# A change to a kernel

A Trainium2 kernel in Tile for eight cores. Each change is traced through the code before it is run; then its result is given, and at the end why.

## The reference

~~~python
import numpy as np
import jax
import jax.numpy as jnp
def _softmax(x, axis=-1):
    return jax.nn.softmax(x, axis=axis)
def _gelu(x):
    return jax.nn.gelu(x, approximate=True)
def _silu(x):
    return jax.nn.silu(x)
def _sigmoid(x):
    return jax.nn.sigmoid(x)
def _layernorm(x, axis=-1, eps=1e-05):
    m = jnp.mean(x, axis=axis, keepdims=True)
    v = jnp.var(x, axis=axis, keepdims=True)
    return (x - m) / jnp.sqrt(v + eps)
def _scatter_add(tgt, idx, src, axis=0):
    return tgt.at[idx].add(src)
def _segment_sum(src, seg, n):
    return jax.ops.segment_sum(src, seg, n)
kernel_name = 'mk_adj_resnorm_d1_adj_r2_5ab0a3'
def setup_float32(seed: int=0):
    np.random.seed(seed)
    _w = jnp.asarray
    def _rec_inputs():
        import jax
        import jax.numpy as jnp
        _gk = jax.random.key(0)
        x = -0.0002928 + 1 * jax.random.normal(jax.random.fold_in(_gk, 1), (8192, 256), jnp.float32)
        _a = jax.random.bernoulli(jax.random.fold_in(_gk, 2), 0.00195312, (8192, 8192))
        _a = jnp.logical_or(_a, jnp.swapaxes(_a, -1, -2))
        _a = jnp.logical_or(_a, jnp.eye(8192, dtype=bool))
        _af = _a.astype(jnp.float32)
        _af = _af * jax.random.uniform(jax.random.fold_in(_gk, 3), (8192, 8192), jnp.float32, 0.05, 1)
        adj = _af
        return (x, adj)
    x, adj = _rec_inputs()
    def _L0_gnn_setup():
        import jax, jax.numpy as jnp
        import numpy as np
        EPS = 1e-08
        key = jax.random.key(0)
        k1, k2, k3, k4 = jax.random.split(key, 4)
        N, IN, OUT = (4096, 256, 256)
        x = jax.random.normal(k1, (N, IN), dtype=jnp.float32)
        adj = jax.random.uniform(k2, (N, N), dtype=jnp.float32)
        W = jax.random.normal(k3, (OUT, IN), dtype=jnp.float32) * (1.0 / np.sqrt(IN))
        b = jax.random.normal(k4, (OUT,), dtype=jnp.float32) * 0.01
        return {'x': x, 'adj': adj, 'W': W, 'b': b}
    _L0_gnn_all = _L0_gnn_setup()
    _L0_gnn_in = {k: v for k, v in _L0_gnn_all.items() if k in ('W', 'b')}
    del _L0_gnn_all
    return {'x': x, 'adj': adj, 'L0_gnn_W': _L0_gnn_in['W'], 'L0_gnn_b': _L0_gnn_in['b']}
def reference_float32(x, adj, L0_gnn_W, L0_gnn_b):
    import jax
    import jax.numpy as jnp
    def _L0_gnn_ref(x, adj, W, b):
        import jax, jax.numpy as jnp
        import numpy as np
        EPS = 1e-08
        deg = adj.sum(axis=1)
        dis = (deg + EPS) ** (-0.5)
        a_norm = dis[:, None] * adj * dis[None, :]
        h = a_norm @ x
        return h @ W.T + b
    x = _layernorm(x + _L0_gnn_ref(x, adj, L0_gnn_W, L0_gnn_b), axis=-1)
    return x
_drawn_inputs = setup_float32
def setup_float32(seed=0):
    import zlib
    import numpy as np
    out = dict(_drawn_inputs(seed))
    spreads = {}
    factors = {'L0_gnn_b': 6.272}
    for name, (base, spread) in spreads.items():
        noise = np.random.default_rng([zlib.crc32(name.encode()), seed]).standard_normal(out[name].shape)
        drawn = base * np.exp(spread * noise) if base else spread * noise
        out[name] = jnp.asarray(drawn.astype(out[name].dtype))
    for name, factor in factors.items():
        out[name] = (out[name] * factor).astype(out[name].dtype)
    return out
def setup_inputs():
    return {k: jnp.asarray(v).astype(jnp.bfloat16) for k, v in setup_float32(0).items()}
def reference(**inputs):
    out = reference_float32(**{k: v.astype(jnp.float32) for k, v in inputs.items()})
    return jax.tree.map(lambda v: v.astype(jnp.bfloat16), out)
~~~

## The kernel

This version passes the check below.

~~~python
from concourse import mybir
import concourse.bass as bass
from concourse.libnrt import PhysicalAddress, get_dma_mask_from_physical, logical_to_physical_core_id
from concourse.masks import make_identity
F32 = mybir.dt.float32
BF16 = mybir.dt.bfloat16
ACT = mybir.ActivationFunctionType
ALU = mybir.AluOpType
ENG = mybir.EngineType
NB = 5
class Op:
    def __init__(self, eng, dur, fn, deps, prio):
        self.eng, self.dur, self.fn, self.deps, self.prio = eng, dur, fn, deps, prio
        self.end = None
class Plan:
    LAT = {"DMA": 1.9, "NET": 0.1, "SP": 0.0}
    def __init__(self):
        self.ops = []
    def op(self, eng, dur, fn, deps=(), prio=5):
        o = Op(eng, dur, fn, [d for d in deps if d is not None], prio)
        self.ops.append(o)
        return o
    def ready(self, o):
        return max([d.end + (0.02 if d.eng == o.eng else self.LAT.get(d.eng, 0.12)) for d in o.deps], default=0.0)
    def run(self):
        free, left = {}, list(self.ops)
        while left:
            best = {}
            for n, o in enumerate(left):
                if any(d.end is None for d in o.deps):
                    continue
                best.setdefault(o.eng, []).append((self.ready(o), o.prio, n, o))
            pick = None
            for eng, cands in best.items():
                t = max(free.get(eng, 0.0), min(c[0] for c in cands))
                c = min((c for c in cands if c[0] <= t), key=lambda c: (c[1], c[2]))
                if pick is None or t < pick[0]:
                    pick = (t, c[3])
            t, o = pick
            o.start, o.end = t, t + o.dur
            free[o.eng] = t if o.eng == "NET" else o.end
            left.remove(o)
            if o.fn is not None:
                o.fn()
def input_shard_spec():
    return {"adj": (("core_a", "core_b", "hbm"), None)}
def kernel(tc, ins, outs):
    nc = tc.nc
    x, adj, W, b = ins["x"], ins["adj"], ins["L0_gnn_W"], ins["L0_gnn_b"]
    out = outs[0]
    pid = nc.sync.partition_id()
    adj_v = adj[:, :].rearrange("(k b r s) (q f) -> k b s q r f", k=8, b=2, r=32, s=2, q=4)
    x_v = x[:, :].rearrange("(q h k b c s) d -> k h b q c (s d)", q=4, h=2, k=8, b=2, c=32, s=2)
    out_k = out[:, :].rearrange("(R k n) d -> k R (n d)", R=8, k=8)
    out_own = out[:, :].rearrange("(R k b r s) d -> R k b s r d", R=8, k=8, b=2, r=32, s=2)
    land = nc.dram_tensor("land", [8192, 256], BF16)
    land_k = land[:, :].rearrange("(R k n) d -> k R (n d)", R=8, k=8)
    land_rows = land[:, :].rearrange("(R k b r s) d -> R k b s r d", R=8, k=8, b=2, r=32, s=2)
    with (
        tc.sbuf_pool(name="const", bufs=1) as const,
        tc.sbuf_pool(name="big", bufs=1) as big,
        tc.sbuf_pool(name="stage", bufs=NB) as stage,
        tc.sbuf_pool(name="small", bufs=2) as small,
        tc.sbuf_pool(name="work", bufs=2) as work,
        tc.psum_pool(name="acc", bufs=1) as accp,
        tc.psum_pool(name="ps", bufs=1) as ps,
        tc.psum_pool(name="po", bufs=2) as po,
    ):
        AT = [big.tile([128, 32, 128, 2], BF16, name=f"AT{k}") for k in range(8)]
        X = [big.tile([128, 2, 2, 512], BF16, name=f"X{k}") for k in range(8)]
        ev = [small.tile([128, 32], F32, name=f"ev{k}", bufs=1) for k in range(8)]
        for k in range(8):
            nc.gpsimd.memset(ev[k][:], 0.0)
        srow = [small.tile([128, 32], F32, name=f"srow{k}", bufs=1) for k in range(8)]
        for k in range(8):
            nc.gpsimd.memset(srow[k][:], 0.0)
        S = [[small.tile([128, 128], F32, name=f"S{i}{e}", bufs=1) for e in range(2)] for i in range(2)]
        for i in range(2):
            for e in range(2):
                nc.gpsimd.memset(S[i][e][:], 0.0)
        mps = ps.tile([128, 512], F32, name="mps")
        bank_of = [(0, 0), (0, 1), (1, 0), (1, 1), (2, 0), (2, 1), (3, 0), (4, 0)]
        last_in = [1, 3, 5, 6, 7]
        banks = [accp.tile([128, 2, 2, 128], F32, name=f"acc{g}") for g in range(5)]
        acc = [banks[g][:, e] for g, e in bank_of]
        mine = [const.tile([128, 256], BF16, name=f"mine{k}") for k in range(8)]
        xown = const.tile([128, 8, 256], BF16, name="xown")
        bias = const.tile([128, 256], BF16, name="bias")
        wsb = const.tile([128, 2, 256], BF16, name="wsb")
        WT = const.tile([128, 2, 256], BF16, name="WT")
        disown = const.tile([128, 8], F32, name="disown")
        def split(ap):
            return ap.rearrange("(q c) f -> q c f", q=4)
        zero = const.tile([128, 512], BF16, name="zero")
        nc.vector.memset(zero[:], 0.0)
        epsd = const.tile([128, 1], F32, name="epsd")
        nc.vector.memset(epsd[:], 1e-8)
        epsl = const.tile([128, 1], F32, name="epsl")
        nc.vector.memset(epsl[:], 1e-5)
        first = const.tile([128, 1], F32, name="first")
        nc.scalar.activation(first[:], epsl[:], ACT.Sqrt)
        ones = const.tile([128, 1], F32, name="ones")
        nc.vector.memset(ones[:], 1.0)
        identb = const.tile([128, 128], BF16, name="identb")
        make_identity(nc, identb[:])
        identf = const.tile([128, 128], F32, name="identf")
        make_identity(nc, identf[:])
        Q = const.tile([128, 32], F32, name="Q")
        nc.vector.tensor_reduce(
            Q[:], identf[:].rearrange("p (q r) -> p r q", q=4), axis=mybir.AxisListType.X, op=ALU.add
        )
        Mq = const.tile([128, 4], F32, name="Mq")
        nc.vector.tensor_reduce(
            Mq[:], identf[:, 0:32].rearrange("p (q e) -> p q e", q=4), axis=mybir.AxisListType.X, op=ALU.add
        )
        Ma = const.tile([128, 8], F32, name="Ma")
        nc.vector.tensor_reduce(
            Ma[:], identf[:, 0:32].rearrange("p (q e) -> p e q", q=4), axis=mybir.AxisListType.X, op=ALU.add
        )
        with tc.collective(
            replica_groups=[list(range(8))], shared_outs=[e[0:32] for e in ev] + [land[:, :]], sems=16
        ) as cc:
            sems = cc.sems
            T = {}
            plan = Plan()
            op = plan.op
            def load_slice(k, a):
                T[k, a] = stage.tile([128, 2048], BF16, name="T")
                nc.sync.dma_start(out=T[k, a][:], in_=adj_v[k, a // 2, a % 2])
            def load_x(k, h, b_):
                nc.sync.dma_start(out=X[k][:, h, b_], in_=x_v[k, h, b_])
            def transpose(k, a):
                nc.vector.transpose(
                    AT[k][:, :, 32 * a : 32 * a + 32, :].rearrange("p m i s -> p m (i s)").bitcast(F32),
                    T[k, a][:].bitcast(F32).rearrange("p (m c) -> p m c", c=32),
                )
            def sum_act(k, a, lo, hi, e):
                junk = work.tile([128, 2048], BF16, name="junk", bufs=1)
                nc.scalar.activation(
                    junk[:, lo:hi], T[k, a][:, lo:hi], ACT.Copy,
                    accum_out=S[k % 2][e][:, a : a + 1],
                )
            def sum_vec(eng, k, a, lo, hi, e):
                eng.tensor_reduce(
                    S[k % 2][e][:, a : a + 1], T[k, a][:, lo:hi], axis=mybir.AxisListType.X, op=ALU.add
                )
            def dr(k):
                return mps[:, 64 + 32 * k : 96 + 32 * k]
            def deg(k):
                for e in range(2):
                    nc.tensor.matmul(dr(k), lhsT=S[k % 2][e][:], rhs=Q[:], start=e == 0, stop=e == 1)
            def power(k):
                nc.scalar.activation(srow[k][0:4, :], dr(k)[0:4, :], ACT.Sqrt, bias=epsd[0:4, :])
            def bcast(k):
                inc = cc.remote_dma_broadcast_einops(
                    ev[k][0:32].rearrange_multi_partition("(R g) f -> R g f", g=4),
                    srow[k][0:4, :],
                    remote_sem=sems[k],
                    repeat="R p f -> S R p f",
                )
                cc.wait_inc(sems[k], inc, acquire=[ev[k][0:32]])
            exs = {}
            def expand(k):
                exs[k] = small.tile([128, 4, 32], F32, name="ex", bufs=2)
                nc.vector.tensor_tensor(
                    exs[k][:],
                    ev[k][:].unsqueeze(1).broadcast_to([128, 4, 32]),
                    Mq[:].unsqueeze(2).broadcast_to([128, 4, 32]),
                    op=ALU.mult,
                )
            def dmat(k):
                nc.tensor.matmul(
                    mps[:, 8 * k : 8 * k + 8], lhsT=exs[k][:].rearrange("p q r -> p (q r)"), rhs=Ma[:],
                    start=True, stop=True,
                )
            def scale(eng, k, h, a):
                v = X[k][:, h, a // 2, 256 * (a % 2) : 256 * (a % 2) + 256]
                d = Dsb[:, k, 4 * h + a : 4 * h + a + 1]
                if eng == "ACT":
                    nc.scalar.activation(v, v, ACT.Copy, scale=d)
                else:
                    nc.vector.tensor_scalar_mul(v, v, d)
            Dsb = const.tile([128, 8, 8], F32, name="Dsb")
            def d_copy(k):
                nc.vector.reciprocal(Dsb[:, k], mps[:, 8 * k : 8 * k + 8])
            def own_expand(k):
                exs["o", k] = small.tile([128, 4, 32], F32, name="exo", bufs=2)
                nc.gpsimd.tensor_tensor(
                    exs["o", k][:],
                    srow[k][:].unsqueeze(1).broadcast_to([128, 4, 32]),
                    Ma[:, 0:4].unsqueeze(2).broadcast_to([128, 4, 32]),
                    op=ALU.mult,
                )
            def own_mat(k):
                nc.tensor.matmul(
                    mps[:, 320 + k : 321 + k], lhsT=exs["o", k][:].rearrange("p q r -> p (q r)"), rhs=ones[:],
                    start=True, stop=True,
                )
            def mm(j, i, h, stop):
                for t in range(4):
                    b_, s = t // 2, t % 2
                    for half in range(2):
                        lo = 256 * s + 128 * half
                        nc.tensor.matmul(
                            acc[i][:, half],
                            lhsT=X[j][:, h, b_, lo : lo + 128],
                            rhs=AT[i][:, 16 * h + 2 * j + b_, :, s],
                            start=False,
                            stop=stop and t == 3 and half == 1,
                        )
            fin = {}
            def f_copy(k):
                hT = fin["h", k] = work.tile([128, 2, 128], BF16, name="hT")
                nc.scalar.copy(hT[:].rearrange("p h r -> p (h r)"), acc[k][:].rearrange("p h r -> p (h r)"))
            def f_mat(k):
                o = fin["o", k] = po.tile([128, 256], F32, name="o")
                for h in range(2):
                    nc.tensor.matmul(
                        o[:], lhsT=fin["h", k][:, h, :], rhs=WT[:, h, :], start=h == 0, stop=h == 1
                    )
            def f_norm(k):
                o = fin["o", k]
                y = work.tile([128, 256], F32, name="y")
                nc.vector.scalar_tensor_tensor(
                    y[:], o[:], disown[:, k : k + 1], xown[:, k, :], op0=ALU.mult, op1=ALU.add
                )
                st = work.tile([128, 6], F32, name="st")
                nc.vector.bn_stats(st[:], y[:])
                mv = work.tile([128, 2], F32, name="mv")
                nc.vector.bn_aggr(mv[:], st[:])
                rs = work.tile([128, 1], F32, name="rs")
                sd = work.tile([128, 1], F32, name="sd")
                nc.scalar.activation(sd[:], mv[:, 1:2], ACT.Sqrt, bias=epsl[:])
                nc.vector.reciprocal(rs[:], sd[:])
                nc.vector.tensor_scalar(
                    mine[k][:], y[:], mv[:, 0:1], rs[:], op0=ALU.subtract, op1=ALU.mult
                )
            def zero_banks():
                for bank in banks:
                    nc.tensor.matmul(
                        bank[:].rearrange("p e h r -> p (e h r)"), lhsT=zero[:, 0:128], rhs=zero[:],
                        start=True, stop=False,
                    )
            def w_transpose(h, t):
                wps = po.tile([128, 128], BF16, name="wps", tag="o")
                nc.tensor.transpose(wps[:], wsb[:, t, 128 * h : 128 * h + 128], identb[:])
                nc.vector.tensor_copy(WT[:, h, 128 * t : 128 * t + 128], wps[:])
            def load_own(a):
                xo = x[:, :].rearrange("(R n) d -> R n d", R=8)[bass.ds(pid, 1)]
                xo = xo.rearrange("o (k b r s) d -> o b s r k d", k=8, b=2, r=32, s=2)
                nc.sync.dma_start(out=xown[32 * a : 32 * a + 32], in_=xo[0, a // 2, a % 2])
            def dma(ns, fn, deps=()):
                return op("DMA", ns, None, [op("SP", 0.57, fn, deps)])
            V, A, P, E = "DVE", "ACT", "POOL", "PE"
            zb = op(E, 2.2, zero_banks, prio=0)
            L, tr, sm, dg, bc, sc, un, oe, om = {}, {}, {}, {}, {}, {}, {}, {}, {}
            done_units = {}
            order = [(k, a) for k in range(8) for a in range(4)]
            for k in range(8):
                for a in range(4):
                    n = 4 * k + a
                    free = []
                    if n >= NB:
                        old = order[n - NB]
                        free = [tr[old]] + sm[old]
                    L[k, a] = dma(1.59, lambda k=k, a=a: load_slice(k, a), free)
                    tr[k, a] = op(V, 1.14, lambda k=k, a=a: transpose(k, a), [L[k, a]], prio=5)
                    gone = [dg[k - 2]] if k >= 2 else []
                    if a < 3:
                        sm[k, a] = [op(A, 1.91, lambda k=k, a=a: sum_act(k, a, 0, 2048, 0), [L[k, a]] + gone, prio=5)]
                    else:
                        sm[k, a] = [
                            op(A, 1.06, lambda k=k, a=a: sum_act(k, a, 0, 1024, 0), [L[k, a]] + gone, prio=0),
                            op(V, 1.14, lambda k=k, a=a: sum_vec(nc.vector, k, a, 1024, 2048, 1), [L[k, a]] + gone, prio=0),
                        ]
                xl = {
                    (h, b_): dma(0.4, lambda k=k, h=h, b_=b_: load_x(k, h, b_)) for h in range(2) for b_ in range(2)
                }
                dg[k] = op(E, 0.3, lambda k=k: deg(k), sum([sm[k, a] for a in range(4)], []) + [zb], prio=0)
                pw = op(A, 0.17, lambda k=k: power(k), [dg[k]], prio=-1)
                bc[k] = op("NET", 1.7, None, [op(P, 0.1, lambda k=k: bcast(k), [pw], prio=-1)])
                oe[k] = op(P, 0.4, lambda k=k: own_expand(k), [pw] + ([om[k - 2]] if k >= 2 else []))
                om[k] = op(E, 0.2, lambda k=k: own_mat(k), [oe[k]], prio=1)
                ex = op(V, 0.2, lambda k=k: expand(k), [bc[k]], prio=-1)
                dm = op(E, 0.2, lambda k=k: dmat(k), [ex], prio=0)
                dcp = op(V, 0.12, lambda k=k: d_copy(k), [dm], prio=-1)
                for h in range(2):
                    for a in range(4):
                        eng, dur = (A, 0.31) if h == 1 and a < 3 else (V, 0.2)
                        sc[k, h, a] = op(
                            eng, dur, lambda eng=eng, k=k, h=h, a=a: scale(eng, k, h, a), [dcp, xl[h, a // 2]], prio=1
                        )
                todo = [(j, k) for j in range(k)] + [(k, i) for i in range(k + 1)]
                for j, i in todo:
                    for h in range(2):
                        late = j >= 6
                        prio = (100 + 10 * i + j) if late else 10 + max(i, j)
                        deps = [sc[j, h, a] for a in range(4)] + [tr[i, a] for a in range(4)]
                        last = j == 7 and h == 1
                        if last:
                            need = [i] if i not in last_in or i > 5 else [i, i - 1]
                            deps += [u for (jj, ii, hh), u in un.items() if ii in need]
                        un[j, i, h] = op(
                            E, 0.53, lambda j=j, i=i, h=h, s=last and i in last_in: mm(j, i, h, s), deps, prio
                        )
            wl = dma(0.4, lambda: nc.sync.dma_start(out=wsb[:], in_=W[:, :].rearrange("(t p) d -> p t d", p=128)))
            bl = dma(0.3, lambda: nc.sync.dma_start(out=bias[:], in_=b[:].partition_broadcast(128)))
            xo = [dma(0.5, lambda a=a: load_own(a)) for a in range(4)]
            xb = [
                op(P, 0.63, lambda k=k: nc.gpsimd.tensor_tensor(xown[:, k, :], xown[:, k, :], bias[:], op=ALU.add),
                   [bl] + xo)
                for k in range(8)
            ]
            wt = None
            for h in range(2):
                for t in range(2):
                    wt = op(E, 0.3, lambda h=h, t=t: w_transpose(h, t), [wl, wt], prio=1)
            ow = op(V, 0.07, lambda: nc.vector.reciprocal(disown[:], mps[:, 320:328]), [om[k] for k in range(8)], prio=0)
            fm = {}
            fn = {}
            for k in range(8):
                g = k | 1 if k < 6 else k
                fc = op(A, 0.3, lambda k=k: f_copy(k), [un[7, g, 1], un[7, k, 1], fm.get(k - 2)], prio=2)
                fm[k] = op(E, 0.27, lambda k=k: f_mat(k), [fc, wt, fn.get(k - 2)], prio=0)
                fn[k] = op(V, 1.25, lambda k=k: f_norm(k), [fm[k], ow, xb[k]], prio=2)
            with tc.manual_schedule():
                plan.run()
            for arm in tc.SwitchCoreId([ENG.Pool, ENG.SP], n=128):
                rank = arm.logical % 8
                if rank:
                    dst = logical_to_physical_core_id(arm.logical - rank, arm.node_id_4)
                    pa = PhysicalAddress.from_phys(dst, node_id=arm.node_id_4)
                    mask = get_dma_mask_from_physical(arm.pa.phys, dst)
                    keep, m = 0, mask
                    while bin(keep).count("1") < 8:
                        low = m & -m
                        keep |= low
                        m ^= low
                    for k in range(8):
                        cc.remote_dma(
                            land_rows[rank, k],
                            mine[k][:],
                            remote_sem=sems[8 + k],
                            pid=pa.pnc,
                            routing_id=pa.rid,
                            dma_engine_mask=keep,
                        )
                else:
                    for k in range(8):
                        for b_ in range(2):
                            nc.sync.dma_start(
                                out=out_own[0, k, b_],
                                in_=mine[k][64 * b_ : 64 * b_ + 64],
                            )
                        cc.wait_inc(sems[8 + k], 7 * 8, acquire=[land_k[k]])
                        nc.sync.dma_start(out=out_k[k, 1:8], in_=land_k[k, 1:8])
~~~

## The check

Each version is built for the chip and then run in the instruction-level simulator with its race detector on. The run must end, and the outputs must be finite and agree with the reference within bounds. A version can fail by a data race, a semaphore race, a deadlock, NaN or inf, wrong values, a read of memory that it has not written, or a refusal by the build. The simulator fills memory that was never written with NaN and refuses most reads of bytes that still belong to an earlier tile. Tile gives a tile its slot at its first write; tiles of one tag take their slots in the order in which the code first writes them, while other ready work may be reordered; a deadlock over slots is found when the kernel is built. The race detector takes semaphore waits and drains, with what follows from them, as order. Queue order serves between TensorE's matmuls and transposes, except in the row-tile case below; on another engine it does not order a compute instruction's write after an earlier compute instruction's read, whatever the distance. It also counts as data races, when nothing orders them, two engines on one PSUM bank and 32-partition quadrant, reads included; two matmuls from different row tiles of one tiling mode into one bank and quadrant; and two Pool instructions in which different Q7 cores both read or both write the same 16 partitions, the cores being counted from each operand's start partition. A wait on an engine's compute instruction covers its earlier compute instructions. Most reads of SBUF or PSUM bytes last written under another tensor's name are refused, padding included.

## Change 1, to the kernel above

~~~diff
--- before.py
+++ after.py
@@ -141,8 +141,11 @@
                     accum_out=S[k % 2][e][:, a : a + 1],
                 )
             def sum_vec(eng, k, a, lo, hi, e):
-                eng.tensor_reduce(
-                    S[k % 2][e][:, a : a + 1], T[k, a][:, lo:hi], axis=mybir.AxisListType.X, op=ALU.add
+                mid = (lo + hi) // 2
+                junk = work.tile([128, 1024], BF16, name="junkv", bufs=1)
+                eng.scalar_tensor_tensor(
+                    junk[:, 0 : mid - lo], T[k, a][:, lo:mid], 1.0, T[k, a][:, mid:hi],
+                    op0=ALU.mult, op1=ALU.add, accum_out=S[k % 2][e][:, a : a + 1],
                 )
             def dr(k):
                 return mps[:, 64 + 32 * k : 96 + 32 * k]
@@ -178,6 +181,8 @@
                 d = Dsb[:, k, 4 * h + a : 4 * h + a + 1]
                 if eng == "ACT":
                     nc.scalar.activation(v, v, ACT.Copy, scale=d)
+                elif eng == "POOL":
+                    nc.gpsimd.tensor_scalar_mul(v, v, d)
                 else:
                     nc.vector.tensor_scalar_mul(v, v, d)
             Dsb = const.tile([128, 8, 8], F32, name="Dsb")
@@ -249,8 +254,10 @@
                 xo = x[:, :].rearrange("(R n) d -> R n d", R=8)[bass.ds(pid, 1)]
                 xo = xo.rearrange("o (k b r s) d -> o b s r k d", k=8, b=2, r=32, s=2)
                 nc.sync.dma_start(out=xown[32 * a : 32 * a + 32], in_=xo[0, a // 2, a % 2])
+            issue = []
             def dma(ns, fn, deps=()):
-                return op("DMA", ns, None, [op("SP", 0.57, fn, deps)])
+                issue.append(op("SP", 0.57, fn, list(deps) + issue[-1:]))
+                return op("DMA", ns, None, [issue[-1]])
             V, A, P, E = "DVE", "ACT", "POOL", "PE"
             zb = op(E, 2.2, zero_banks, prio=0)
             L, tr, sm, dg, bc, sc, un, oe, om = {}, {}, {}, {}, {}, {}, {}, {}, {}
@@ -266,12 +273,16 @@
                     L[k, a] = dma(1.59, lambda k=k, a=a: load_slice(k, a), free)
                     tr[k, a] = op(V, 1.14, lambda k=k, a=a: transpose(k, a), [L[k, a]], prio=5)
                     gone = [dg[k - 2]] if k >= 2 else []
-                    if a < 3:
+                    if a < 2:
                         sm[k, a] = [op(A, 1.91, lambda k=k, a=a: sum_act(k, a, 0, 2048, 0), [L[k, a]] + gone, prio=5)]
                     else:
+                        n_act = 1024 if a == 2 else 768
                         sm[k, a] = [
-                            op(A, 1.06, lambda k=k, a=a: sum_act(k, a, 0, 1024, 0), [L[k, a]] + gone, prio=0),
-                            op(V, 1.14, lambda k=k, a=a: sum_vec(nc.vector, k, a, 1024, 2048, 1), [L[k, a]] + gone, prio=0),
+                            op(A, 0.2 + n_act / 1200, lambda k=k, a=a, n=n_act: sum_act(k, a, 0, n, 0),
+                               [L[k, a]] + gone, prio=0),
+                            op(V, 0.08 + (2048 - n_act) / 1920,
+                               lambda k=k, a=a, n=n_act: sum_vec(nc.vector, k, a, n, 2048, 1),
+                               [L[k, a]] + gone, prio=0),
                         ]
                 xl = {
                     (h, b_): dma(0.4, lambda k=k, h=h, b_=b_: load_x(k, h, b_)) for h in range(2) for b_ in range(2)
@@ -286,7 +297,7 @@
                 dcp = op(V, 0.12, lambda k=k: d_copy(k), [dm], prio=-1)
                 for h in range(2):
                     for a in range(4):
-                        eng, dur = (A, 0.31) if h == 1 and a < 3 else (V, 0.2)
+                        eng, dur = {3: (P, 0.4), 4: (A, 0.4), 5: (A, 0.4), 6: (A, 0.4)}.get(4 * h + a, (V, 0.2))
                         sc[k, h, a] = op(
                             eng, dur, lambda eng=eng, k=k, h=h, a=a: scale(eng, k, h, a), [dcp, xl[h, a // 2]], prio=1
                         )
~~~

### Trace

1. The diff, hunk by hunk.
 - `sum_vec`: `tensor_reduce` becomes `scalar_tensor_tensor` over the two halves of a T range. It has `accum_out` into a column of `S[k % 2][e]` and a new `work` tag `junkv`, [128, 1024] BF16, `bufs=1`.
 - `scale`: a POOL branch, `nc.gpsimd.tensor_scalar_mul(v, v, d)` on X and Dsb.
 - `dma`: a list `issue` chains every SP op to the previous one.
 - Row sums: a = 2 is now split between ACT and DVE at 1024, and a = 3 at 768.
 - Scale engines: index 3 goes to POOL, 4, 5 and 6 to ACT, the rest to DVE.

2. Does the split cover each row of the slice exactly once?
 - For a = 0 and 1, ACT sums 0..2048 into `S[k%2][0]` column a.
 - For a = 2, ACT sums 0..1024. DVE gets lo = 1024, mid = 1536, hi = 2048, so both inputs are 512 wide.
 - For a = 3, ACT sums 0..768. DVE gets lo = 768, mid = 1408, hi = 2048, so both inputs are 640 wide.
 - The output `junk[:, 0 : mid - lo]` is 512 or 640 wide, inside 1024.
 - The multiplier is 1.0 and op1 is add, so the accumulator collects both halves. `S[..][1]` columns 0 and 1 stay at the memset zero, and column 2 is now written before every `deg`.
 - `deg` adds e = 0 and e = 1 in one PSUM group. The lambdas bind `n=n_act` as a default, so the outer `n` does not leak in. The sums agree.

3. Is the new DVE instruction legal?
 - Both tensor inputs are BF16 in SBUF, start at partition 0 and so share a quadrant. The vector page's hang case needs different start quadrants.
 - The accumulator lands in an F32 column at 4-byte alignment. The junk output is BF16, but the sum goes to F32, as `sum_act` does with its own BF16 junk.
 - The Trainium skill states that VectorE computes in FP32 internally. No precision loss of note follows.

4. Can S be overwritten while PE reads it? For k = 2, `gone = [dg[0]]` is a dependency of both halves of `sm[2, 2]`, so the plan emits them after `deg(0)`. Tile then records the PE read of `S[0][1]` against the DVE write and supplies the wait. For k = 7 the same edge is `dg[5]`. Closed by `[L[k, a]] + gone` on both branches.

5. Does the Pool multiply reach anything forbidden?
 - Index 3 is h = 0, a = 3: `X[k][:, 0, 1, 256:512]`, with `Dsb[:, k, 3:4]` as its scalar.
 - Both are SBUF. `d_copy` writes Dsb from PSUM on DVE, so Pool never touches PSUM.
 - All operands start at partition 0, so each Q7 core stays on its own 16 partitions, as in `own_expand`.
 - The write of `v` comes after `load_x` (dependency `xl[h, a // 2]`, here `xl[0, 1]`) and before the matmul, through `sc[j, h, a]`. Tile sees the RAW edges across engines.

6. Does the SP chain close a cycle with the five T slots?
 - First trips: L[0,0] to L[0,3] have no slot dependency. After the x loads, L[1,0] (n = 4) takes the fifth slot.
 - L[1,1] (n = 5) needs `tr[0,0]` and `sm[0,0]`, which need only L[0,0].
 - Middle: L[4,0] (n = 16) needs the readers of order[11] = (2,3). Those need L[2,3] and `dg[0]`.
 - Last: L[7,3] (n = 31) needs (6,2), whose two sums are both in `sm[old]`. These wait on `dg[4]`, all of it earlier in the chain.
 - W, bias and own loads follow. Nothing ahead of L[7,3] in the chain waits for them. No cycle appears.

7. `junkv` has one slot, and every call makes a new tile. Its only accessor is the DVE instruction that writes it; the release depends on that instruction. The next writer is on the same engine and later in emission order, so no slot cycle forms.

8. Does `junkv` fit? It adds 1024 × 2 = 2048 bytes per partition. Sums per partition, with each tile padded to 32 bytes:
 - big: AT 32·128·2·2 = 16384, times 8 = 131072; X 4096 × 8 = 32768. Total 163840.
 - stage: 4096 × 5 = 20480. Running 184320.
 - small: ev 1024, srow 1024, S 4 × 512 = 2048, ex 1024, exo 1024. Total 6144, running 190464.
 - work before the change: junk 4096, hT 1024, y 2048, and st, mv, rs, sd at 2 × 32 each = 256. Total 7424, running 197888.
 - const: mine 4096, xown 4096, bias 512, wsb 1024, WT 1024, disown 32, zero 1024, four one-column tiles 128, identb 256, identf 512, Q 128, Mq and Ma 64, Dsb 256. Total 13152, running 211040.

9. The limit: the Trainium skill's SBUF page gives 224 KiB active less 16 KiB of descriptor scratch, about 208 KiB, which is 212992 bytes. Before the change 1952 bytes remain, consistent with a version that builds. After it the total is 213088, which is 96 bytes over.
 - Does this depend on the padding? Unpadded, st, mv, rs and sd save 176, the four columns save 112 and Mq saves 16, together 304. That would bring 212784, just inside.
 - With the 32-byte padding the pools do not fit, and no pool here is closed before another opens. Any constants reserved by the builder would only reduce the room.

10. Weighing. Sums, engines, slots and orders close. The `junkv` tile, allocated at 1024 columns although 640 are used, carries the padded total past 208 KiB by 96 bytes. A space refusal comes at the build, ahead of anything at run time. The margin is thin and rests on the padding and on the exact usable size. The forecast is a build refusal for space, with a pass as the alternative.

Verdict before the run: the build refuses it (chance of passing: 37 in 100).

### Result

The version was refused by the build.

~~~text
ValueError: Not enough space for pool "work" with 9.25 kb per partition, max_allocated=0 in MemoryType.SB. There was 9 kb per partition left
Pool allocated at kernel.py:86
~~~

## Trying a fix

Steps 8 and 9 found this fault. The message's 9.25 kb for `work` is their 7424 bytes plus the 2048 of `junkv`, 9472 in all, against 9 kb left. `sum_vec` writes at most 640 of the 1024 columns, so the allocation should shrink to that width.

~~~diff
--- before.py
+++ after.py
@@ -143,5 +143,5 @@
             def sum_vec(eng, k, a, lo, hi, e):
                 mid = (lo + hi) // 2
-                junk = work.tile([128, 1024], BF16, name="junkv", bufs=1)
+                junk = work.tile([128, 640], BF16, name="junkv", bufs=1)
                 eng.scalar_tensor_tensor(
                     junk[:, 0 : mid - lo], T[k, a][:, lo:mid], 1.0, T[k, a][:, mid:hi],
~~~

At 640 columns `junkv` takes 1280 bytes, so `work` needs 8704 bytes, or 8.5 kb, under the 9 kb left. The two call widths, 512 and 640, still fit the tile. Slot count and order stay the same. What remains is whatever the refusal hid: the accumulator form of `scalar_tensor_tensor`, the Pool scaling, or an emission order altered by the SP chain. Their traces close, so a pass is likely. Chance of passing: 83 in 100.

The patched version passed the check.

The pass confirms that `work` fits once `junkv` has 640 columns, and that no second fault stood behind the refusal in the check; the patched version was not run on a chip. The patch cures the fault and gives up nothing, since the widest slice written is 640. The SP chain, the Pool scale and the split sums stay, though no run tested any of them alone.

## Why change 1 failed

The pools of one memory space share each partition's bytes, and a pool takes the padded size of each tag times its buffers, whatever part of a tile is written. The rule rests on the allocator, and the build's message bears it out. Before the change `work` took 7424 bytes, 7.25 KiB, which fitted in what the pools opened before it had left. The declared width of `junkv` alone used up that room, though `mid - lo` never passes 640.

On a chip. The build refuses this version, so no program exists and nothing reaches a chip.

The trace in hindsight. The forecast was right, and steps 8 and 9 decided it. Two figures in step 9 are off if the printed 9 kb is exact: "1952 bytes remain" should be 9216 − 7424 = 1792, and "96 bytes over" should be 9472 − 9216 = 256; step 10 repeats the 96. The printed lines do not show where the gap of 160 bytes comes from.

The doubt over padding is settled: 9.25 kb agrees with the padded small tiles, while unpadded ones would give 9296 bytes. The patched version keeps the SP chain, the Pool scale and the split sums, so its pass bears out the conclusions of steps 2 to 7.

To carry over. When a change adds a scratch tile to a nearly full SBUF, add up its pool in padded bytes with its buffers, and compare the tile's declared width with the widest slice written.
